# New rotation of the three transpose PSUM banks in the attention-pooling kernel

A Trainium2 kernel in raw Bass, reviewed for correctness before it was run.

## The reference

~~~python
import numpy as np
import jax
import jax.numpy as jnp
def _softmax(x, axis=-1):
    return jax.nn.softmax(x, axis=axis)
def _gelu(x):
    return jax.nn.gelu(x, approximate=True)
def _silu(x):
    return jax.nn.silu(x)
def _sigmoid(x):
    return jax.nn.sigmoid(x)
def _layernorm(x, axis=-1, eps=1e-05):
    m = jnp.mean(x, axis=axis, keepdims=True)
    v = jnp.var(x, axis=axis, keepdims=True)
    return (x - m) / jnp.sqrt(v + eps)
def _scatter_add(tgt, idx, src, axis=0):
    return tgt.at[idx].add(src)
def _segment_sum(src, seg, n):
    return jax.ops.segment_sum(src, seg, n)
kernel_name = 'mk_rec_standalone_d1_rec_r8_2bf238'
def setup_inputs(seed: int=0):
    np.random.seed(seed)
    _w = jnp.asarray
    def _rec_inputs():
        import jax
        import jax.numpy as jnp
        _rk = jax.random.key(seed)
        r_behavior_emb = -0.000161372 + 0.999968 * jax.random.normal(jax.random.fold_in(_rk, 1), (512, 200, 128), jnp.float32)
        r_candidate_emb = 0.00222621 + 0.99962 * jax.random.normal(jax.random.fold_in(_rk, 2), (512, 128), jnp.float32)
        return (r_behavior_emb, r_candidate_emb)
    r_behavior_emb, r_candidate_emb = _rec_inputs()
    def _L0_rec_setup():
        import jax, jax.numpy as jnp
        import numpy as np
        B, S, E = (512, 200, 128)
        ATT_H, MLP_H = (128, 256)
        def _glorot(key, shape):
            fan_in, fan_out = (shape[0], shape[1])
            lim = np.sqrt(6.0 / (fan_in + fan_out)).astype(np.float32)
            return jax.random.uniform(key, shape, jnp.float32, -lim, lim)
        key = jax.random.key(seed)
        ks = jax.random.split(key, 10)
        return {'behavior_emb': jax.random.normal(ks[0], (B, S, E), jnp.float32), 'candidate_emb': jax.random.normal(ks[1], (B, E), jnp.float32), 'fc1_w': _glorot(ks[2], (2 * E, ATT_H)), 'fc1_b': jnp.zeros((ATT_H,), jnp.float32), 'fc2_w': _glorot(ks[3], (ATT_H, 1)), 'fc2_b': jnp.zeros((1,), jnp.float32), 'mlp1_w': _glorot(ks[4], (2 * E, MLP_H)), 'mlp1_b': jnp.zeros((MLP_H,), jnp.float32), 'mlp2_w': _glorot(ks[5], (MLP_H, 1)), 'mlp2_b': jnp.zeros((1,), jnp.float32)}
    _L0_rec_all = _L0_rec_setup()
    _L0_rec_in = {k: v for k, v in _L0_rec_all.items() if k in ('fc1_w', 'fc1_b', 'fc2_w', 'fc2_b', 'mlp1_w', 'mlp1_b', 'mlp2_w', 'mlp2_b')}
    del _L0_rec_all
    return {'r_behavior_emb': r_behavior_emb, 'r_candidate_emb': r_candidate_emb, 'L0_rec_fc1_w': _L0_rec_in['fc1_w'], 'L0_rec_fc1_b': _L0_rec_in['fc1_b'], 'L0_rec_fc2_w': _L0_rec_in['fc2_w'], 'L0_rec_fc2_b': _L0_rec_in['fc2_b'], 'L0_rec_mlp1_w': _L0_rec_in['mlp1_w'], 'L0_rec_mlp1_b': _L0_rec_in['mlp1_b'], 'L0_rec_mlp2_w': _L0_rec_in['mlp2_w'], 'L0_rec_mlp2_b': _L0_rec_in['mlp2_b']}
def reference(r_behavior_emb, r_candidate_emb, L0_rec_fc1_w, L0_rec_fc1_b, L0_rec_fc2_w, L0_rec_fc2_b, L0_rec_mlp1_w, L0_rec_mlp1_b, L0_rec_mlp2_w, L0_rec_mlp2_b):
    import jax
    import jax.numpy as jnp
    def _L0_rec_ref(behavior_emb, candidate_emb, fc1_w, fc1_b, fc2_w, fc2_b, mlp1_w, mlp1_b, mlp2_w, mlp2_b):
        import jax, jax.numpy as jnp
        import numpy as np
        B, S, E = (512, 200, 128)
        ATT_H, MLP_H = (128, 256)
        def _glorot(key, shape):
            fan_in, fan_out = (shape[0], shape[1])
            lim = np.sqrt(6.0 / (fan_in + fan_out)).astype(np.float32)
            return jax.random.uniform(key, shape, jnp.float32, -lim, lim)
        W_b, W_c = (fc1_w[:E], fc1_w[E:])
        h = jax.nn.relu(jnp.einsum('bse,eh->bsh', behavior_emb, W_b) + (candidate_emb @ W_c)[:, None, :] + fc1_b)
        scores = jnp.einsum('bsh,h->bs', h, fc2_w[:, 0]) + fc2_b[0]
        attn = jax.nn.softmax(scores, axis=-1)
        user_interest = jnp.einsum('bse,bs->be', behavior_emb, attn)
        x = jnp.concatenate([user_interest, candidate_emb], axis=1)
        z = jax.nn.relu(x @ mlp1_w + mlp1_b)
        logit = (z @ mlp2_w + mlp2_b)[:, 0]
        return logit
    y = _L0_rec_ref(r_behavior_emb, r_candidate_emb, L0_rec_fc1_w, L0_rec_fc1_b, L0_rec_fc2_w, L0_rec_fc2_b, L0_rec_mlp1_w, L0_rec_mlp1_b, L0_rec_mlp2_w, L0_rec_mlp2_b)
    return y
_drawn_inputs = setup_inputs
def setup_inputs(seed=0):
    import zlib
    import numpy as np
    out = dict(_drawn_inputs(seed))
    spreads = {'L0_rec_fc1_b': (0.0, 0.8), 'L0_rec_mlp1_b': (0.0, 0.1)}
    factors = {}
    for name, (base, spread) in spreads.items():
        noise = np.random.default_rng([zlib.crc32(name.encode()), seed]).standard_normal(out[name].shape)
        drawn = base * np.exp(spread * noise) if base else spread * noise
        out[name] = jnp.asarray(drawn.astype(out[name].dtype))
    for name, factor in factors.items():
        out[name] = (out[name] * factor).astype(out[name].dtype)
    return out
~~~

## The kernel before

This version passed the check below.

~~~python
from contextlib import ExitStack
import concourse.bass as bass
from concourse import mybir
F32 = mybir.dt.float32
F32R = mybir.dt.float32r
ALU = mybir.AluOpType
ACT = mybir.ActivationFunctionType
AX = mybir.AxisListType
P = 128
PARTS = 8
GROUPS = [4, 4, 4, 4, 3, 3, 3]
NG = len(GROUPS)
STARTS = [sum(GROUPS[:k]) for k in range(NG)]
X_BUFS = 4
SCALAR_TILES = [5, 2, 2, 1, 1, 1, 0]
BY_SCALAR = sum(SCALAR_TILES)
BY_POOL = 21 - BY_SCALAR
SUMMED = 4
SPLIT_BUFS = 4
Z_BANKS = 3
Z_SHORT = (1, 27)
T_SHORT = (19, 21)
T_BANKS = 3
Q = 32
PIECES = 3
WARM_UP = 7
AHEAD = 3
LOW_AHEAD = 2
TAIL = 4
def rotation(n, short):
    count = X_BUFS * NG
    slots = list(range(n))
    for g in range(n, 2 * count):
        by_age = sorted(range(n), key=lambda b: max(i for i, used in enumerate(slots) if used == b))
        slots.append(by_age[1 if g % count in short else 0])
    assert slots[:count] == slots[count:]
    used = [next(d for d in range(1, count) if slots[count + g - d] == slots[g]) for g in range(count)]
    return slots[:count], used
ROTATION = {"split": rotation(SPLIT_BUFS, ()), "z": rotation(Z_BANKS, Z_SHORT), "xt": rotation(T_BANKS, T_SHORT)}
def slot(q, k, buffers):
    return ROTATION[buffers][0][q * NG + k]
def back(q, k, buffers):
    return ROTATION[buffers][1][q * NG + k]
FIRST_COLS = {"ident": P, "row_mask": 3 * P // PARTS, "fold": Q, "row_first": P // PARTS, "same_row": P,
              "w_b": P, "w_c": P, "b1": 1, "f2": 1, "b2": 1}
LATER_COLS = {"w_mlp": 4 * P, "b_mlp": 2, "w_out": 2, "b_out": 1}
def attention_pooling_kernel(nc, behavior, candidate, first, later, out):
    B, S, E = behavior.shape
    H = P
    assert E == P and S % PARTS == 0
    TILES = S // PARTS
    ROWS = P // PARTS
    CHUNKS = B // ROWS
    NB = B // P
    assert sum(GROUPS) == TILES and CHUNKS % X_BUFS == 0 and X_BUFS == 4
    RUN = (TILES + 1) // 2
    RUN_START = [0, TILES - RUN]
    FIRST_RUN_GROUPS = next(k for k in range(NG) if STARTS[k] >= RUN)
    PART_CHUNKS = [(0, CHUNKS - TAIL), (CHUNKS - TAIL, CHUNKS)]
    CAND_PARTS = [(0, 1), (1, NB)]
    DIRECT = BY_SCALAR + BY_POOL
    assert TILES - DIRECT == SUMMED == P // Q and STARTS[5] < DIRECT < STARTS[6]
    behavior_v = behavior.rearrange("(c r) (a t) e -> c (r a) (t e)", r=ROWS, a=PARTS)
    with ExitStack() as ctx:
        def sb(name, shape, dt=F32):
            return ctx.enter_context(nc.sbuf_tensor(name, shape, dt))
        def sem(name):
            return ctx.enter_context(nc.semaphore(name))
        x = [sb(f"x{i}", [P, TILES * E]) for i in range(X_BUFS)]
        xh = [sb(f"xh{i}", [P, 4 * P], F32R) for i in range(SPLIT_BUFS)]
        xl = [sb(f"xl{i}", [P, 4 * P], F32R) for i in range(SPLIT_BUFS)]
        hidden = [sb(f"hidden{i}", [P, TILES, P]) for i in range(2)]
        scores = [sb(f"scores{i}", [P, RUN * Q]) for i in range(2)]
        part_max = sb("part_max", [P, Q])
        part_max_t = sb("part_max_t", [P, Q])
        row_max_t = sb("row_max_t", [P, Q // PARTS])
        row_max_wide = sb("row_max_wide", [P, Q])
        row_max = sb("row_max", [P, Q])
        exp_bias = [sb(f"exp_bias{i}", [P, 1]) for i in range(2)]
        weights = [sb(f"weights{i}", [P, TILES]) for i in range(2)]
        weights_by_row = [sb(f"weights_by_row{i}", [P, TILES, 2 * ROWS]) for i in range(2)]
        weighted = [sb(f"weighted{i}", [P, DIRECT * E]) for i in range(2)]
        weight_sums = sb("weight_sums", [P, CHUNKS, 2])
        pooled4 = sb("pooled4", [P, P])
        pooled_t = sb("pooled_t", [P, B])
        cand = sb("cand", [P, NB, E])
        cand_t = sb("cand_t", [P, B])
        first_sb = sb("first_sb", [P, sum(FIRST_COLS.values())])
        later_sb = sb("later_sb", [P, sum(LATER_COLS.values())])
        def part_of(tile, cols, name):
            names = list(cols)
            at = sum(cols[n] for n in names[:names.index(name)])
            return tile[:, at:at + cols[name]]
        ident, row_mask, fold, row_first, same_row, w_b, w_c, b1, f2, b2 = (
            part_of(first_sb, FIRST_COLS, n) for n in FIRST_COLS)
        w_mlp, b_mlp, w_out, b_out = (part_of(later_sb, LATER_COLS, n) for n in LATER_COLS)
        w_mlp = w_mlp.rearrange("p (n h) -> p n h", n=2)
        pair_half = [slice(0, ROWS), slice(ROWS, 2 * ROWS)]
        pair_mask = [row_mask[:, ROWS:3 * ROWS], row_mask[:, 0:2 * ROWS]]
        row_mask = row_mask[:, ROWS:2 * ROWS]
        w_hi = sb("w_hi", [P, H], F32R)
        w_lo = sb("w_lo", [P, H], F32R)
        f2_col = sb("f2_col", [P, 2 * Q])
        ones = sb("ones", [P, P])
        neg_bias = sb("neg_bias", [P, B])
        neg_f2 = sb("neg_f2", [P, 1])
        bias_f2 = sb("bias_f2", [P, B])
        shift_sel = sb("shift_sel", [P, CHUNKS, ROWS])
        shift = sb("shift", [P, CHUNKS])
        sums = sb("sums", [P, CHUNKS])
        inv_sums = sb("inv_sums", [P, CHUNKS])
        inv_sel = sb("inv_sel", [P, CHUNKS, ROWS])
        pooled_n = sb("pooled_n", [P, B])
        z_all = sb("z_all", [P, 2, B])
        logit = sb("logit", [P, 2, B // (P // Q)])
        quarter = [(b - a) * ROWS // (P // Q) for a, b in PART_CHUNKS]
        xt_ps = [ctx.enter_context(nc.psum_tensor(f"xt_ps{i}", [P, 512], F32)) for i in range(T_BANKS)]
        z_ps = [ctx.enter_context(nc.psum_tensor(f"z_ps{i}", [P, 512], F32)) for i in range(Z_BANKS)]
        s_ps = ctx.enter_context(nc.psum_tensor("s_ps", [P, 512], F32))
        u_ps = ctx.enter_context(nc.psum_tensor("u_ps", [P, 512], F32))
        mlp_ps = [[xt_ps[0], xt_ps[2]], [s_ps, u_ps]]
        logit_ps = xt_ps[1]
        inverse_ps = [z_ps[0], z_ps[1]]
        last_pair_ps = z_ps[2]
        last = (X_BUFS - 1, NG - 1)
        pass
        x_piece = [sem(f"x_piece{i}") for i in range(PIECES)]
        x_loaded = [sem(f"x_loaded{i}") for i in range(X_BUFS)]
        x_rest_loaded = [sem(f"x_rest_loaded{i}") for i in range(X_BUFS)]
        first_loaded = sem("first_loaded")
        cand_loaded = [sem(f"cand_loaded{i}") for i in range(2)]
        later_loaded = sem("later_loaded")
        ones_made = sem("ones_made")
        f2_col_made = sem("f2_col_made")
        part_max_cleared = sem("part_max_cleared")
        w_hi_made = sem("w_hi_made")
        w_lo_made = sem("w_lo_made")
        cand_t_done = sem("cand_t_done")
        cand_t_copied = sem("cand_t_copied")
        bias_done = sem("bias_done")
        setup_step = sem("setup_step")
        neg_f2_made = sem("neg_f2_made")
        bias_f2_made = sem("bias_f2_made")
        shift_done = sem("shift_done")
        shift_made = sem("shift_made")
        transposed = sem("transposed")
        xh_made = sem("xh_made")
        xl_made = sem("xl_made")
        z_done = sem("z_done")
        hidden_made = sem("hidden_made")
        scores_done = sem("scores_done")
        softmax_step = sem("softmax_step")
        weights_made = sem("weights_made")
        scalar_weighted = sem("scalar_weighted")
        rows_cleared = sem("rows_cleared")
        pool_step = sem("pool_step")
        last_masked = sem("last_masked")
        pooled4_copied = sem("pooled4_copied")
        pooled_t_done = sem("pooled_t_done")
        u_free = sem("u_free")
        pooled_done = sem("pooled_done")
        mlp_step = sem("mlp_step")
        row_sums_done = sem("row_sums_done")
        inv_done = sem("inv_done")
        z_all_done = sem("z_all_done")
        z_all_relu = sem("z_all_relu")
        logit_done = sem("logit_done")
        logit_made = sem("logit_made")
        stored = sem("stored")
        SOFTMAX_STEPS = 7
        POOL_STEPS = 7
        OFFLOADED = CHUNKS - 2
        BIAS_STEP = 3
        SUM_STEP = (0, 4)
        SHIFT_STEP = (0, 5)
        FIRST = 3
        def periods(eng, body):
            for c in range(FIRST):
                body(c, c % X_BUFS, c)
            with eng.Fori(0, (CHUNKS - FIRST - 1) // X_BUFS) as turn:
                for j in range(FIRST, FIRST + X_BUFS):
                    body(turn * X_BUFS + j, j % X_BUFS, FIRST)
            body(CHUNKS - 1, (CHUNKS - 1) % X_BUFS, CHUNKS - 1)
        def hidden_view(buf, k):
            return hidden[buf][:, STARTS[k]:STARTS[k] + GROUPS[k], :].rearrange("p t (b s) -> p t b s", s=PARTS)
        def score_runs(buf):
            return scores[buf][:, :].rearrange("p (t r) -> p r t", r=Q)[:, 0:2, :]
        block = ctx.enter_context(nc.Block())
        @block.sync
        def _(sp):
            cuts = [0, *(STARTS[k] * E for k in range(1, PIECES + 1)), DIRECT * E, TILES * E]
            arrivals = [*x_piece, x_loaded[0], x_rest_loaded[0]]
            candidate_v = candidate.rearrange("(n p) e -> p n e", p=P)
            for i, arrived in enumerate(arrivals):
                sp.dma_start(x[0][:, cuts[i]:cuts[i + 1]], behavior_v[0, :, cuts[i]:cuts[i + 1]]).then_inc(arrived, 16)
                if i in (0, 2):
                    a, b = CAND_PARTS[i // 2]
                    sp.dma_start(cand[:, a:b, :], candidate_v[:, a:b, :]).then_inc(cand_loaded[i // 2], 16)
            cut = DIRECT * E
            for c in range(1, X_BUFS):
                if c == 2:
                    sp.dma_start(later_sb[:, :], later).then_inc(later_loaded, 16)
                sp.dma_start(x[c][:, 0:cut], behavior_v[c, :, 0:cut]).then_inc(x_loaded[c], 16)
                sp.dma_start(x[c][:, cut:], behavior_v[c, :, cut:]).then_inc(x_rest_loaded[c], 16)
            with sp.Fori(0, CHUNKS // X_BUFS - 1) as turn:
                for j in range(X_BUFS):
                    c = turn * X_BUFS + (X_BUFS + j)
                    sp.wait_ge(scalar_weighted, (c + (1 - X_BUFS)) * BY_SCALAR)
                    sp.wait_ge(pool_step, (c - X_BUFS) * POOL_STEPS + 2)
                    sp.dma_start(x[j][:, 0:cut], behavior_v[c, :, 0:cut]).then_inc(x_loaded[j], 16)
                    sp.wait_ge(pooled_done, c + (2 - X_BUFS))
                    sp.dma_start(x[j][:, cut:], behavior_v[c, :, cut:]).then_inc(x_rest_loaded[j], 16)
            for part, (a, b) in enumerate(PART_CHUNKS):
                sp.wait_ge(logit_made, part + 1)
                sp.dma_start(out[a * ROWS:b * ROWS].rearrange("(g n) -> g n", g=P // Q),
                             logit[0:P:Q, part, 0:quarter[part]]).then_inc(stored, 16)
            sp.wait_ge(stored, 2 * 16)
        @block.gpsimd
        def _(pool):
            nc.gpsimd.memset(ones[:, :], 1.0).then_inc(ones_made, 1)
            for buf in range(2):
                nc.gpsimd.memset(weights_by_row[buf][:, :, :], 0.0).then_inc(rows_cleared, 1)
            pool.wait_ge(rows_cleared, 2)
            pool.wait_ge(first_loaded, 16)
            def mask_weights(c, buf, a):
                n = TILES - a
                pool.wait_ge(weights_made, c * 2 + 2)
                if not (isinstance(c, int) and c == 0):
                    pool.wait_ge(pooled_done, c)
                nc.gpsimd.tensor_tensor(
                    weights_by_row[buf][:, a:TILES, pair_half[buf]],
                    weights[buf][:, a:TILES].unsqueeze(2).to_broadcast([P, n, ROWS]),
                    row_mask.unsqueeze(1).to_broadcast([P, n, ROWS]), ALU.mult).then_inc(pool_step, 1)
            def weight_rows(c, q):
                done = c * POOL_STEPS
                tiles = weighted[q % 2]
                mask_weights(c, q % 2, DIRECT)
                nc.gpsimd.tensor_tensor(
                    tiles[:, BY_SCALAR * E:DIRECT * E].rearrange("p (t e) -> p t e", e=E),
                    x[q][:, BY_SCALAR * E:DIRECT * E].rearrange("p (t e) -> p t e", e=E),
                    weights[q % 2][:, BY_SCALAR:DIRECT].unsqueeze(2).to_broadcast([P, BY_POOL, E]),
                    ALU.mult).then_inc(pool_step, 1)
                def add(to, of, n):
                    nc.gpsimd.tensor_tensor(tiles[:, to * E:(to + n) * E], tiles[:, to * E:(to + n) * E],
                                            tiles[:, of * E:(of + n) * E], ALU.add).then_inc(pool_step, 1)
                pool.wait_ge(pool_step, done + 2)
                add(BY_SCALAR, BY_SCALAR + 4, 4)
                pool.wait_ge(pool_step, done + 3)
                add(BY_SCALAR, BY_SCALAR + 8, 1)
                pool.wait_ge(scalar_weighted, c * BY_SCALAR + 8)
                add(0, 4, 4)
                pool.wait_ge(pool_step, done + 5)
                add(0, BY_SCALAR, 4)
                pool.wait_ge(scalar_weighted, c * BY_SCALAR + BY_SCALAR)
                pool.wait_ge(pool_step, done + 6)
                add(0, 8, 4)
            for c in range(2):
                weight_rows(c, c)
            with pool.Fori(0, (OFFLOADED - 2) // X_BUFS) as turn:
                for j in range(2, 2 + X_BUFS):
                    weight_rows(turn * X_BUFS + j, j % X_BUFS)
            mask_weights(OFFLOADED, OFFLOADED % 2, 0)
        @block.scalar
        def _(act):
            act.dma_start(first_sb[:, :], first).then_inc(first_loaded, 16)
            act.wait_ge(setup_step, 1)
            nc.scalar.copy(part_max[:, :], f2_col[:, 0:Q]).then_inc(part_max_cleared, 1)
            act.wait_ge(first_loaded, 16)
            nc.scalar.copy(w_hi[:, :], w_b).then_inc(w_hi_made, 1)
            nc.scalar.mul(neg_f2[:, :], f2, -1.0).then_inc(neg_f2_made, 1)
            def copy_candidates(part):
                a, b = CAND_PARTS[part]
                act.wait_ge(cand_t_done, part + 1)
                nc.scalar.copy(cand_t[:, a * P:b * P], s_ps[:, a * P:b * P]).then_inc(cand_t_copied, 1)
            def high_half(c, q, k, early):
                w = GROUPS[k] * P
                act.wait_ge(transposed, c * NG + (k + 1))
                if not early:
                    act.wait_ge(z_done, c * NG + (k + 1 - back(q, k, "split")))
                nc.scalar.copy(xh[slot(q, k, "split")][:, 0:w],
                               xt_ps[slot(q, k, "xt")][:, 0:w]).then_inc(xh_made, 1)
            def exponents(c, buf, early):
                act.wait_ge(softmax_step, c * SOFTMAX_STEPS + SOFTMAX_STEPS)
                if not early:
                    act.wait_ge(pool_step, (c - 2) * POOL_STEPS + 2)
                runs = score_runs(buf)
                nc.scalar.activation(weights[buf][:, 0:RUN], runs[:, 0, :], ACT.Exp, bias=exp_bias[buf][:, :],
                                     accum_out=weight_sums[:, c, 0:1]).then_inc(weights_made, 1)
                skip = 2 * RUN - TILES
                nc.scalar.activation(weights[buf][:, RUN:TILES], runs[:, 1, skip:RUN], ACT.Exp,
                                     bias=exp_bias[buf][:, :],
                                     accum_out=weight_sums[:, c, 1:2]).then_inc(weights_made, 1)
            def weight_tiles(c, q, a, b):
                if a == 0 and b > 0:
                    act.wait_ge(weights_made, c * 2 + 2)
                    if not (isinstance(c, int) and c == 0):
                        act.wait_ge(pooled_done, c)
                for t in range(a, b):
                    nc.scalar.mul(weighted[q % 2][:, t * E:(t + 1) * E], x[q][:, t * E:(t + 1) * E],
                                  weights[q % 2][:, t:t + 1]).then_inc(scalar_weighted, 1)
            def copy_pooled4(c, bank):
                act.wait_ge(pooled_done, c + 2)
                nc.scalar.copy(pooled4[:, :], bank[:, 0:P]).then_inc(pooled4_copied, 2)
            def copy_pooled_t(c, bank):
                act.wait_ge(pooled_t_done, c + 1)
                nc.scalar.copy(pooled_t[:, bass.ds((c - 1) * ROWS, 2 * ROWS)],
                               bank[:, P:P + 2 * ROWS]).then_inc(u_free, 2)
            def bias_times_f2():
                act.wait_ge(setup_step, 3)
                act.wait_ge(neg_f2_made, 1)
                nc.scalar.mul(bias_f2[:, :], neg_bias[:, :], neg_f2[:, :]).then_inc(bias_f2_made, 1)
            def relu(part, m):
                a, b = PART_CHUNKS[part]
                act.wait_ge(z_all_done, 2 * part + m + 1)
                nc.scalar.activation(z_all[:, m, a * ROWS:b * ROWS], mlp_ps[part][m][:, 0:(b - a) * ROWS], ACT.Relu,
                                     bias=b_mlp[:, m:m + 1]).then_inc(z_all_relu, 1)
            high_half(0, 0, 0, True)
            copy_candidates(0)
            high_half(0, 0, 1, True)
            high_half(0, 0, 2, True)
            def period(c, q, phase):
                for k in range(NG):
                    if phase == 0 and k == 0:
                        copy_candidates(1)
                    if k + AHEAD < NG:
                        high_half(c, q, k + AHEAD, phase == 0 and k + AHEAD < SPLIT_BUFS)
                    elif phase != CHUNKS - 1:
                        high_half(c + 1, (q + 1) % X_BUFS, k + AHEAD - NG, False)
                    if phase == 0 and k == 2:
                        bias_times_f2()
                    if k == 1 and phase >= 3 and (q - 3) % 2 == 1:
                        copy_pooled4(c - 3, u_ps)
                    if k == 4 and phase >= 3 and (q - 3) % 2 == 1:
                        copy_pooled_t(c - 3, u_ps)
                    if phase >= 2:
                        weight_tiles(c - 2, (q + 2) % X_BUFS, sum(SCALAR_TILES[:k]), sum(SCALAR_TILES[:k + 1]))
                    if k == 5 and phase >= 1:
                        exponents(c - 1, (q + 1) % 2, phase <= 2)
            periods(act, period)
            copy_pooled4(CHUNKS - 3, u_ps)
            copy_pooled_t(CHUNKS - 3, u_ps)
            exponents(CHUNKS - 1, (CHUNKS - 1) % 2, False)
            copy_pooled4(CHUNKS - 1, last_pair_ps)
            relu(0, 0)
            copy_pooled_t(CHUNKS - 1, last_pair_ps)
            relu(0, 1)
            relu(1, 0)
            relu(1, 1)
        @block.vector
        def _(dve):
            nc.vector.memset(f2_col[:, :], 0.0).then_inc(setup_step, 1)
            dve.wait_ge(first_loaded, 16)
            dve.wait_ge(setup_step, 1)
            nc.vector.tensor_copy(f2_col[:, Q:Q + 1], f2).then_inc(f2_col_made, 1)
            dve.wait_ge(w_hi_made, 1)
            nc.vector.tensor_tensor(w_lo[:, :], w_b, w_hi[:, :].bitcast(F32), ALU.subtract).then_inc(w_lo_made, 1)
            def negative_bias(part):
                a, b = (n * P for n in CAND_PARTS[part])
                dve.wait_ge(bias_done, part + 1)
                nc.vector.tensor_scalar(neg_bias[:, a:b], u_ps[:, a:b], b1, -1.0,
                                        ALU.add, ALU.mult).then_inc(setup_step, 1)
            def shifts():
                dve.wait_ge(shift_done, 1)
                nc.vector.tensor_tensor(shift_sel[:, :, :], u_ps[:, :].rearrange("p (c r) -> p c r", r=ROWS),
                                        row_mask.unsqueeze(1).to_broadcast([P, CHUNKS, ROWS]), ALU.mult).then_inc(u_free, 1)
                dve.wait_ge(u_free, 1)
                nc.vector.reduce_sum(shift[:, :], shift_sel[:, :, :], axis=AX.X).then_inc(setup_step, 1)
                dve.wait_ge(setup_step, 4)
                nc.vector.tensor_scalar(shift[:, :], shift[:, :], b2, None, ALU.add).then_inc(shift_made, 1)
            def low_half(c, q, k):
                w = GROUPS[k] * P
                h = xh[slot(q, k, "split")][:, 0:w]
                dve.wait_ge(xh_made, c * NG + (k + 1))
                nc.vector.tensor_tensor(xl[slot(q, k, "split")][:, 0:w], xt_ps[slot(q, k, "xt")][:, 0:w],
                                        h.bitcast(F32), ALU.subtract).then_inc(xl_made, 1)
            def biased_max(c, q, k, early):
                t = GROUPS[k]
                dve.wait_ge(z_done, c * NG + (k + 1))
                if k == 0 and not early:
                    dve.wait_ge(scores_done, c - 1)
                z = z_ps[slot(q, k, "z")][:, 0:t * P].rearrange("p (t b s) -> p t b s", b=ROWS, s=PARTS)
                nb = neg_bias[:, bass.ds(c * ROWS, ROWS)].unsqueeze(1).unsqueeze(3)
                nc.vector.tensor_tensor(hidden_view(q % 2, k), z, nb.to_broadcast([P, t, ROWS, PARTS]),
                                        ALU.max).then_inc(hidden_made, 1)
            def softmax(c, buf, step, early):
                done = c * SOFTMAX_STEPS + step
                if step == 0:
                    dve.wait_ge(scores_done, c + 1)
                    if not early:
                        dve.wait_ge(weights_made, c * 2 - 2)
                    op = nc.vector.transpose(scores[buf][:, :], s_ps[:, 0:RUN * Q])
                else:
                    dve.wait_ge(softmax_step, done)
                if step == 1:
                    if early:
                        dve.wait_ge(part_max_cleared, 1)
                    op = nc.vector.tensor_reduce(part_max[:, 0:1], score_runs(buf), axis=AX.XY, op=ALU.max)
                if step == 2:
                    op = nc.vector.transpose(part_max_t[:, :], part_max[:, :])
                if step == 3:
                    op = nc.vector.tensor_reduce(row_max_t[:, :], part_max_t[:, :].rearrange("p (b s) -> p b s", s=PARTS),
                                                 axis=AX.X, op=ALU.max)
                if step == 4:
                    op = nc.vector.tensor_copy(row_max_wide[:, :].rearrange("p (b s) -> p b s", s=PARTS),
                                               row_max_t[:, :].unsqueeze(2).to_broadcast([P, Q // PARTS, PARTS]))
                if step == 5:
                    op = nc.vector.transpose(row_max[:, :], row_max_wide[:, :])
                if step == 6:
                    own = shift[:, bass.ds(c, 1)]
                    op = nc.vector.scalar_tensor_tensor(exp_bias[buf][:, :], row_max[:, 0:1], own, own,
                                                        ALU.add, ALU.subtract, reverse1=True)
                op.then_inc(softmax_step, 1)
            def inverses(part, step):
                a, b = PART_CHUNKS[part]
                row_sums = inverse_ps[part]
                if step == 0:
                    dve.wait_ge(weights_made, 2 * b)
                    op = nc.vector.tensor_tensor(sums[:, a:b], weight_sums[:, a:b, 0], weight_sums[:, a:b, 1], ALU.add)
                if step == 1:
                    dve.wait_ge(row_sums_done, part + 1)
                    op = nc.vector.reciprocal(inv_sums[:, a:b], row_sums[:, 0:b - a])
                if step == 2:
                    dve.wait_ge(mlp_step, 4 * part + 2)
                    op = nc.vector.tensor_tensor(
                        inv_sel[:, a:b, :], inv_sums[:, a:b].unsqueeze(2).to_broadcast([P, b - a, ROWS]),
                        row_first.unsqueeze(1).to_broadcast([P, b - a, ROWS]), ALU.mult)
                op.then_inc(mlp_step, 1)
            def normalise(part):
                a, b = PART_CHUNKS[part]
                inv = inverse_ps[part]
                dve.wait_ge(inv_done, part + 1)
                dve.wait_ge(u_free, b + 1)
                nc.vector.tensor_tensor(pooled_n[:, a * ROWS:b * ROWS], inv[:, 0:(b - a) * ROWS],
                                        pooled_t[:, a * ROWS:b * ROWS], ALU.mult).then_inc(mlp_step, 1)
            low_half(0, 0, 0)
            low_half(0, 0, 1)
            negative_bias(0)
            dve.wait_ge(setup_step, 2)
            def period(c, q, phase):
                for k in range(NG):
                    if phase == 0 and k == BIAS_STEP:
                        negative_bias(1)
                    if k + LOW_AHEAD < NG:
                        low_half(c, q, k + LOW_AHEAD)
                    elif phase != CHUNKS - 1:
                        low_half(c + 1, (q + 1) % X_BUFS, k + LOW_AHEAD - NG)
                    if phase >= 1 and 1 <= k <= 4:
                        softmax(c - 1, (q + 1) % 2, 2 * (k - 1), phase <= 2)
                    biased_max(c, q, k, phase < 2)
                    if phase >= 1 and 1 <= k <= 3:
                        softmax(c - 1, (q + 1) % 2, 2 * (k - 1) + 1, phase <= 2)
                    if phase == SHIFT_STEP[0] and k == SHIFT_STEP[1]:
                        shifts()
                    if phase == CHUNKS - 1 and k == 4:
                        inverses(0, 0)
            periods(dve, period)
            last = CHUNKS - 1
            inverses(0, 1)
            inverses(0, 2)
            for step in range(SOFTMAX_STEPS):
                softmax(last, last % 2, step, False)
            normalise(0)
            def mask_last(run):
                a, b = [0, RUN, TILES][run:run + 2]
                buf = last % 2
                dve.wait_ge(weights_made, 2 * last + 1 + run)
                if run == 0:
                    dve.wait_ge(pooled_done, last)
                nc.vector.tensor_tensor(
                    weights_by_row[buf][:, a:b, pair_half[buf]],
                    weights[buf][:, a:b].unsqueeze(2).to_broadcast([P, b - a, ROWS]),
                    row_mask.unsqueeze(1).to_broadcast([P, b - a, ROWS]), ALU.mult).then_inc(last_masked, 1)
            mask_last(0)
            mask_last(1)
            for step in range(3):
                inverses(1, step)
            normalise(1)
            for part in range(2):
                dve.wait_ge(logit_done, part + 1)
                nc.vector.tensor_scalar(logit[:, part, 0:quarter[part]], logit_ps[:, 0:quarter[part]], b_out, None,
                                        ALU.add).then_inc(logit_made, 1)
        @block.tensor
        def _(pe):
            def transpose(c, q, k, loaded, early):
                if loaded is not None:
                    pe.wait_ge(loaded[0], loaded[1])
                if not early:
                    pe.wait_ge(xl_made, c * NG + (k + 1 - back(q, k, "xt")))
                for j in range(GROUPS[k]):
                    t = STARTS[k] + j
                    op = nc.tensor.transpose(xt_ps[slot(q, k, "xt")][:, j * P:(j + 1) * P],
                                             x[q][:, t * E:(t + 1) * E], ident)
                op.then_inc(transposed, 1)
            def products(c, q, k, early):
                w = GROUPS[k] * P
                s = slot(q, k, "split")
                z = z_ps[slot(q, k, "z")][:, 0:w]
                pe.wait_ge(xl_made, c * NG + (k + 1))
                if not early:
                    pe.wait_ge(hidden_made, c * NG + (k + 1 - back(q, k, "z")))
                nc.tensor.matmul(z, w_hi[:, :], xh[s][:, 0:w], start=True, stop=False)
                nc.tensor.matmul(z, w_lo[:, :], xh[s][:, 0:w], start=False, stop=False)
                nc.tensor.matmul(z, w_hi[:, :], xl[s][:, 0:w], start=False, stop=True).then_inc(z_done, 1)
            def score(c, buf, r, first):
                if first:
                    pe.wait_ge(f2_col_made, 1)
                pe.wait_ge(hidden_made, c * NG + (NG if r == 1 else FIRST_RUN_GROUPS))
                if r == 0 and not first:
                    pe.wait_ge(softmax_step, c * SOFTMAX_STEPS - (SOFTMAX_STEPS - 1))
                for g in range(P // Q):
                    op = nc.tensor.matmul(
                        s_ps[g * Q:(g + 1) * Q, 0:RUN * Q].rearrange("p (t s) -> p t s", s=Q),
                        f2_col[:, Q - r:2 * Q - r],
                        hidden[buf][:, RUN_START[r]:RUN_START[r] + RUN, g * Q:(g + 1) * Q],
                        start=(r == 0), stop=(r == 1), tile_position=(0, g * Q))
                if r == 1:
                    op.then_inc(scores_done, 1)
            def sum_tile(bank, g, weights_ap, rows_ap, start, stop):
                return nc.tensor.matmul(bank[g * Q:(g + 1) * Q, 0:P], weights_ap, rows_ap,
                                        start=start, stop=stop, tile_position=(0, g * Q))
            def weighted_sum(c, q):
                buf = q % 2
                pe.wait_ge(pool_step, c * POOL_STEPS + POOL_STEPS)
                if buf == 0:
                    pe.wait_ge(u_free, c + 1)
                for g in range(SUMMED):
                    t = DIRECT + g
                    sum_tile(u_ps, g, weights_by_row[buf][:, t, :], x[q][:, t * E:(t + 1) * E], buf == 0, False)
                for g in range(SUMMED):
                    op = sum_tile(u_ps, g, pair_mask[buf], weighted[buf][:, g * E:(g + 1) * E], False, buf == 1)
                op.then_inc(pooled_done, 1)
            def weighted_sum_alone(c):
                buf = c % 2
                if buf == 0:
                    pe.wait_ge(pool_step, OFFLOADED * POOL_STEPS + 1)
                    pe.wait_ge(hidden_made, CHUNKS * NG)
                for t in range(TILES):
                    if buf == 1 and t in (0, RUN):
                        pe.wait_ge(last_masked, 1 + (t == RUN))
                    op = sum_tile(last_pair_ps, t % SUMMED, weights_by_row[buf][:, t, :],
                                  x[c % X_BUFS][:, t * E:(t + 1) * E], buf == 0 and t < SUMMED,
                                  buf == 1 and t >= TILES - SUMMED)
                op.then_inc(pooled_done, 1)
            def transpose_sums(c, bank):
                pe.wait_ge(pooled4_copied, c + 1)
                nc.tensor.matmul(bank[:, P:P + 2 * ROWS], pooled4[:, :], fold, start=True,
                                 stop=True).then_inc(pooled_t_done, 2)
            def shift_sums():
                pe.wait_ge(bias_f2_made, 1)
                nc.tensor.matmul(u_ps[:, :], ones[:, :], bias_f2[:, :], start=True, stop=True).then_inc(shift_done, 1)
            def row_sums(part):
                a, b = PART_CHUNKS[part]
                pe.wait_ge(mlp_step, 4 * part + 1)
                nc.tensor.matmul(inverse_ps[part][:, 0:b - a], same_row, sums[:, a:b],
                                 start=True, stop=True).then_inc(row_sums_done, 1)
            def spread_inverses(part):
                a, b = PART_CHUNKS[part]
                pe.wait_ge(mlp_step, 4 * part + 3)
                nc.tensor.matmul(inverse_ps[part][:, 0:(b - a) * ROWS], ones[:, :],
                                 inv_sel[:, a:b, :].rearrange("p c r -> p (c r)"),
                                 start=True, stop=True).then_inc(inv_done, 1)
            def mlp_candidates(part, m):
                a, b = (n * ROWS for n in PART_CHUNKS[part])
                if part == 0 and m == 0:
                    pe.wait_ge(later_loaded, 16)
                if part == 1 and m == 0:
                    pe.wait_ge(softmax_step, (CHUNKS - 1) * SOFTMAX_STEPS + 1)
                if part == 1 and m == 1:
                    pe.wait_ge(u_free, OFFLOADED + 1)
                nc.tensor.matmul(mlp_ps[part][m][:, 0:b - a], w_mlp[:, 1, m * P:(m + 1) * P], cand_t[:, a:b],
                                 start=True, stop=False)
            def mlp_pooled(part, m):
                a, b = (n * ROWS for n in PART_CHUNKS[part])
                pe.wait_ge(mlp_step, 4 * part + 4)
                nc.tensor.matmul(mlp_ps[part][m][:, 0:b - a], w_mlp[:, 0, m * P:(m + 1) * P], pooled_n[:, a:b],
                                 start=False, stop=True).then_inc(z_all_done, 1)
            def logits(part):
                if part == 1:
                    pe.wait_ge(logit_made, 1)
                for m in range(2):
                    pe.wait_ge(z_all_relu, 2 * part + m + 1)
                    for g in range(P // Q):
                        op = nc.tensor.matmul(logit_ps[g * Q:g * Q + 1, 0:quarter[part]], w_out[:, m:m + 1],
                                              z_all[:, m, bass.ds(PART_CHUNKS[part][0] * ROWS + g * quarter[part],
                                                                  quarter[part])],
                                              start=(m == 0), stop=(m == 1), tile_position=(0, g * Q))
                op.then_inc(logit_done, 1)
            def transpose_candidates(part):
                a, b = CAND_PARTS[part]
                pe.wait_ge(cand_loaded[part], 16)
                for n in range(a, b):
                    op = nc.tensor.transpose(s_ps[:, n * P:(n + 1) * P], cand[:, n, :], ident)
                op.then_inc(cand_t_done, 1)
            def bias_products(part):
                a, b = (n * P for n in CAND_PARTS[part])
                pe.wait_ge(cand_t_copied, part + 1)
                if part > 0:
                    pe.wait_ge(setup_step, 2)
                nc.tensor.matmul(u_ps[:, a:b], w_c, cand_t[:, a:b], start=True, stop=True).then_inc(bias_done, 1)
            pe.wait_ge(ones_made, 1)
            for n in range(WARM_UP):
                op = nc.tensor.matmul(z_ps[0][:, 0:P], ones[:, :], ones[:, :], start=True, stop=True)
            op.then_inc(pooled_done, 1)
            pe.wait_ge(first_loaded, 16)
            transpose(0, 0, 0, (x_piece[0], 16), True)
            transpose_candidates(0)
            transpose(0, 0, 1, (x_piece[1], 16), True)
            bias_products(0)
            transpose(0, 0, 2, (x_piece[2], 16), True)
            pe.wait_ge(w_lo_made, 1)
            def loads(c, q):
                return (c + (X_BUFS - q)) * (16 // X_BUFS)
            def transpose_ahead(c, q, k, phase):
                if k + AHEAD < NG:
                    arrived = None
                    if phase == 0 and k == 0:
                        arrived = (x_loaded[0], 16)
                    if k + AHEAD == 5:
                        arrived = (x_rest_loaded[q], loads(c, q))
                    transpose(c, q, k + AHEAD, arrived, False)
                elif phase != CHUNKS - 1:
                    nq = (q + 1) % X_BUFS
                    transpose(c + 1, nq, k + AHEAD - NG,
                              (x_loaded[nq], loads(c + 1, nq)) if k == NG - AHEAD else None, False)
            def period(c, q, phase):
                for k in range(NG):
                    products(c, q, k, phase == 0 and k < Z_BANKS)
                    late = False
                    if not late:
                        transpose_ahead(c, q, k, phase)
                    if k == 0 and phase >= 3:
                        weighted_sum(c - 3, (q + 1) % X_BUFS)
                    if k == 0 and phase >= 1:
                        score(c - 1, (q + 1) % 2, 1, False)
                    if k == 5:
                        score(c, q % 2, 0, phase == 0)
                    if late:
                        transpose_ahead(c, q, k, phase)
                    if k == 3 and phase >= 3 and (q - 3) % 2 == 1:
                        transpose_sums(c - 3, u_ps)
                    if k == 4 and phase == CHUNKS - 1:
                        mlp_candidates(0, 0)
                    if phase == 0 and k == 0:
                        transpose_candidates(1)
                    if phase == 0 and k == 1:
                        bias_products(1)
                    if phase == SUM_STEP[0] and k == SUM_STEP[1]:
                        shift_sums()
                    if phase == CHUNKS - 1 and k == 5:
                        row_sums(0)
            periods(pe, period)
            last = CHUNKS - 1
            mlp_candidates(0, 1)
            weighted_sum(last - 2, (last - 2) % X_BUFS)
            score(last, last % 2, 1, False)
            spread_inverses(0)
            transpose_sums(last - 2, u_ps)
            mlp_candidates(1, 0)
            weighted_sum_alone(last - 1)
            mlp_candidates(1, 1)
            weighted_sum_alone(last)
            row_sums(1)
            mlp_pooled(0, 0)
            transpose_sums(last, last_pair_ps)
            spread_inverses(1)
            mlp_pooled(0, 1)
            for m in range(2):
                mlp_pooled(1, m)
            logits(0)
            logits(1)
def layout_constants():
    import numpy as np
    p = np.arange(P)[:, None]
    rows = np.arange(P // PARTS)[None, :]
    row_mask = p // PARTS == rows
    zeros = np.zeros_like(row_mask)
    each = [p == p.T, np.concatenate([zeros, row_mask, zeros], axis=1), p % Q == np.arange(Q)[None, :],
            row_mask & (p % PARTS == 0), p // PARTS == p.T // PARTS]
    return [m.astype(np.float32) for m in each]
def kernel(r_behavior_emb, r_candidate_emb, L0_rec_fc1_w, L0_rec_fc1_b, L0_rec_fc2_w, L0_rec_fc2_b,
           L0_rec_mlp1_w, L0_rec_mlp1_b, L0_rec_mlp2_w, L0_rec_mlp2_b):
    import numpy as np
    import concourse.bacc as bacc
    from concourse.bass_utils import run_bass_kernel_spmd
    def column(v):
        v = np.asarray(v).reshape(-1)
        return np.broadcast_to(v, (P, 1)) if v.size == 1 else v.reshape(-1, P).T
    fc1_w, mlp1_w = np.asarray(L0_rec_fc1_w), np.asarray(L0_rec_mlp1_w)
    first = np.concatenate([*layout_constants(), fc1_w[:P], fc1_w[P:], column(L0_rec_fc1_b),
                            column(L0_rec_fc2_w), column(L0_rec_fc2_b)], axis=1)
    later = np.concatenate([mlp1_w[:P], mlp1_w[P:], column(L0_rec_mlp1_b), column(L0_rec_mlp2_w),
                            column(L0_rec_mlp2_b)], axis=1)
    arrays = {"behavior": r_behavior_emb, "candidate": r_candidate_emb, "first": first, "later": later}
    arrays = {f"in_{name}": np.ascontiguousarray(a) for name, a in arrays.items()}
    nc = bacc.Bacc("TRN2", target_bir_lowering=False, num_devices=1)
    args = [nc.dram_tensor(name, a.shape, mybir.dt.from_np(a.dtype), kind="ExternalInput").ap()
            for name, a in arrays.items()]
    args.append(nc.dram_tensor("out_logit", (r_behavior_emb.shape[0],), F32, kind="ExternalOutput").ap())
    attention_pooling_kernel(nc, *args)
    r = run_bass_kernel_spmd(nc, [arrays], core_ids=[0])
    return r.results[0]["out_logit"]
~~~

## The change

The kernel pushes 28 tile groups per four chunks through three transpose banks. Since 28 is not a multiple of three, two groups per turn take the second-oldest bank so that the pattern repeats. This version moves those two groups to positions 0 and 26, so that the early bank reuse falls around the boundary of the four-chunk turn. The bank index and reuse distance still come from `rotation`, so transposes, high halves and low halves follow the new table.

~~~diff
--- before.py
+++ after.py
@@ -18,9 +18,9 @@
 SUMMED = 4
 SPLIT_BUFS = 4
 Z_BANKS = 3
 Z_SHORT = (1, 27)
-T_SHORT = (19, 21)
+T_SHORT = (0, 26)
 T_BANKS = 3
 Q = 32
 PIECES = 3
 WARM_UP = 7
~~~

## The check

The check is the build for the chip, then a run in the instruction-level simulator with its race detector on. The run must end, and the outputs must be finite and agree with the reference within bounds. The ways it can end:

A. it passes
B. a data race: two accesses to the same memory (SBUF, PSUM or DRAM) that nothing orders, a PSUM bank conflict among them
C. a semaphore race: a wait that different increments can meet, or an increment or clear that is not ordered with a wait and can change what the wait sees
D. deadlock or hang: instructions wait on each other for ever, whether the build finds the cycle, the simulator stops, or the run times out
E. NaN or inf turns up in an output or on the way
F. wrong values: finite, but they differ from the reference by more than the check allows
G. a read of memory that was never written or still holds another tile's data, or an access out of bounds
H. the build refuses the kernel: no space, an operand or instruction that the hardware rules do not allow, or a check of the builder such as low-precision accumulation
I. the chip stops the program with an error

## The review, before the run

**New table.** `rotation(3, (0, 26))` starts with 0, 1, 2.
- Groups 3 to 25 take `g % 3`, so 23, 24, 25 take banks 2, 0, 1.
- At 26 the age order is (2, 0, 1), and the short pick gives bank 0. Group 27 takes bank 2.
- At 28 the order is (1, 0, 2), and the short pick gives bank 0. Groups 29 and 30 take 1 and 2, and the age order is again (0, 1, 2).

The assert `slots[:count] == slots[count:]` holds. The distances are 2 at groups 0 and 26, 4 at groups 1 and 27, and 3 elsewhere.

**Steady-state reuse: safe.** A transpose waits for `xl_made` at `c * NG + (k + 1 - back(q, k, "xt"))`. That is the low half of the bank's previous group. `low_half` itself waits for `xh_made`, so both readers are finished. Group 28 waits for 27 increments (group 26) and group 29 waits for 26 (group 25). Both are right.

**First trips: safe.** Groups 0 to 2 of chunk 0 are `early`. Group 3 waits for one increment.

**Deadlock: none found.** A distance of 2 makes the transpose of g+3, issued after products of g, wait for the low half of g+1. The vector engine issues that at its step g-1, before `biased_max` of g-1. It needs the high half of g+1, and earlier products and earlier scores.

**Split and z buffers: unchanged.** `high_half` waits for `z_done` by the "split" distance, and products wait for `hidden_made` by the "z" distance. `xl_made` still has one producer, in order.

**Second use of the transpose banks: the least trusted place.** `mlp_ps = [[xt_ps[0], xt_ps[2]], [s_ps, u_ps]]` and `logit_ps = xt_ps[1]` name banks by fixed number. The tail therefore depends on which group uses each bank last.
- In the last period c = 31 and q = 3, so its groups are table entries 21 to 27.
- With the old (19, 21), entries 22 to 27 were 0, 1, 2, 0, 1, 2. Bank 0 was last used at entry 25 (k = 4).
- Now entries 25, 26, 27 are 1, 0, 2. Bank 0 is last used at entry 26 (k = 5).

The tensor engine runs `if k == 4 and phase == CHUNKS - 1: mlp_candidates(0, 0)` directly after `products` for k = 4. That call writes `xt_ps[0][:, 0:448]` with `start=True`.
- Its only wait is `later_loaded`.
- The preceding products waited for `xl_made >= 31*7+5`, which covers k = 4 and not k = 5.
- Their other wait, `hidden_made`, covers k = 1 of this chunk (distance 3).
- `transpose_sums` at k = 3 is not issued in this period, because `(q - 3) % 2` is 0. It adds no ordering.

The transpose for k = 5 was issued at PE step 2 into `xt_ps[0][:, 0:384]`. Its readers are `high_half` on the scalar engine and `low_half` on the vector engine, where it is issued at step 3. The first tensor-engine wait covering them is in `products` for k = 5, after the MLP write.

Nothing orders that write against either read. They touch the same bytes of the same bank. If the write lands first, the last chunk's tiles 25 to 27 are split from MLP partial sums. The Trainium skill's PSUM page also counts a matmul write against another engine's read of one bank and quadrant as a collision.

**Other tail banks: safe.** `mlp_candidates(0, 1)` uses bank 2, last used at entry 27, and runs after products of k = 6 have waited for that low half. `logit_ps` uses bank 1, last used at entry 25.

**Shapes, numerics, space:** unchanged.

A: 6%, B: 87%, C: 1%, D: 1%, E: 0.5%, F: 3%, G: 0.5%, H: 0.5%, I: 0.5%.

Forecast: B

## The result

The version failed with a data race.

~~~text
PsumBankConflict: PSUM bank conflict (core 0): PE WRITE(xt_ps0) and the earlier Activation READ(xt_ps0) both use PSUM bank 0, partitions 0-31, and nothing orders them: the earlier instruction is Activation instruction #673 and engine PE is only synchronized with Activation instructions through #670. Two engines may not access one 2048-byte PSUM bank within the same 32-partition quadrant at the same time, reads included and whether or not their bytes overlap (here partitions 0-127 on Activation and 0-127 on PE): the bank is one single-ported RAM per partition and the hardware does not arbitrate. On trn2 the NEFF runs to completion and NRT reports TRAINIUM_NC_ERROR_TYPE_PSUM_COLLISION (NRT_EXEC_COMPLETED_WITH_ERR, code 1004), a colliding read can return corrupted data and a colliding Activation or DVE write is mostly dropped; measured for every pairing of a PE write, an Activation read or write and a DVE read or write in one block, clean across quadrants and across banks. Order the two with a semaphore wait, or put them on different banks. (neuron-cc's scheduler fences such pairs, in a pass concourse does not run; Tile serializes the accesses to each PSUM bank.)
Prior Instruction I-852 : ACT TensorCopy wait:S[z_done]>=219 out=[dt.float32r@xh2_set:[[512, 128], [1, 384]]] in=[dt.float32@xt_ps0_set:[[512, 128], [1, 384]]]  update:S[xh_made]++1
Current Instruction I-2273 :  PE Matmult wait:S[later_loaded]>=16 out=[dt.float32@xt_ps0_set:[[512, 128], [1, 448]]] in=[dt.float32@cand_t_set:[[512, 128], [1, 448]], dt.float32@later_sb_set+256:[[517, 128], [1, 128]]] start_tensor_calc=True stop_tensor_calc=False tile_size=(128, 128) tile_position=(0, 0) 
~~~

## The repair

A later version passed the same check. Against the failing version:

~~~diff
--- before.py
+++ after.py
@@ -19,7 +19,7 @@
 SPLIT_BUFS = 4
 Z_BANKS = 3
 Z_SHORT = (1, 27)
-T_SHORT = (0, 26)
+T_SHORT = (5, 7)
 T_BANKS = 3
 Q = 32
 PIECES = 3
@@ -118,12 +118,13 @@
         z_ps = [ctx.enter_context(nc.psum_tensor(f"z_ps{i}", [P, 512], F32)) for i in range(Z_BANKS)]
         s_ps = ctx.enter_context(nc.psum_tensor("s_ps", [P, 512], F32))
         u_ps = ctx.enter_context(nc.psum_tensor("u_ps", [P, 512], F32))
-        mlp_ps = [[xt_ps[0], xt_ps[2]], [s_ps, u_ps]]
-        logit_ps = xt_ps[1]
-        inverse_ps = [z_ps[0], z_ps[1]]
-        last_pair_ps = z_ps[2]
-        last = (X_BUFS - 1, NG - 1)
-        pass
+        last_xt = [slot(X_BUFS - 1, k, "xt") for k in range(NG)]
+        last_z = [slot(X_BUFS - 1, k, "z") for k in range(NG)]
+        mlp_ps = [[xt_ps[last_xt[4]], xt_ps[last_xt[5]]], [s_ps, u_ps]]
+        logit_ps = xt_ps[last_xt[6]]
+        inverse_ps = [z_ps[last_z[3]], z_ps[last_z[6]]]
+        last_pair_ps = z_ps[last_z[5]]
+        assert len(set(last_xt[4:7])) == 3 and last_z[3] not in last_z[4:7] and last_z[5] != last_z[6]
         x_piece = [sem(f"x_piece{i}") for i in range(PIECES)]
         x_loaded = [sem(f"x_loaded{i}") for i in range(X_BUFS)]
         x_rest_loaded = [sem(f"x_rest_loaded{i}") for i in range(X_BUFS)]
@@ -610,32 +611,26 @@
             pe.wait_ge(w_lo_made, 1)
             def loads(c, q):
                 return (c + (X_BUFS - q)) * (16 // X_BUFS)
-            def transpose_ahead(c, q, k, phase):
-                if k + AHEAD < NG:
-                    arrived = None
-                    if phase == 0 and k == 0:
-                        arrived = (x_loaded[0], 16)
-                    if k + AHEAD == 5:
-                        arrived = (x_rest_loaded[q], loads(c, q))
-                    transpose(c, q, k + AHEAD, arrived, False)
-                elif phase != CHUNKS - 1:
-                    nq = (q + 1) % X_BUFS
-                    transpose(c + 1, nq, k + AHEAD - NG,
-                              (x_loaded[nq], loads(c + 1, nq)) if k == NG - AHEAD else None, False)
             def period(c, q, phase):
                 for k in range(NG):
                     products(c, q, k, phase == 0 and k < Z_BANKS)
-                    late = False
-                    if not late:
-                        transpose_ahead(c, q, k, phase)
+                    if k + AHEAD < NG:
+                        arrived = None
+                        if phase == 0 and k == 0:
+                            arrived = (x_loaded[0], 16)
+                        if k + AHEAD == 5:
+                            arrived = (x_rest_loaded[q], loads(c, q))
+                        transpose(c, q, k + AHEAD, arrived, False)
+                    elif phase != CHUNKS - 1:
+                        nq = (q + 1) % X_BUFS
+                        transpose(c + 1, nq, k + AHEAD - NG,
+                                  (x_loaded[nq], loads(c + 1, nq)) if k == NG - AHEAD else None, False)
                     if k == 0 and phase >= 3:
                         weighted_sum(c - 3, (q + 1) % X_BUFS)
                     if k == 0 and phase >= 1:
                         score(c - 1, (q + 1) % 2, 1, False)
                     if k == 5:
                         score(c, q % 2, 0, phase == 0)
-                    if late:
-                        transpose_ahead(c, q, k, phase)
                     if k == 3 and phase >= 3 and (q - 3) % 2 == 1:
                         transpose_sums(c - 3, u_ps)
                     if k == 4 and phase == CHUNKS - 1:
~~~

## Which parts matter

Each of these was run through the same check:

- only the part of the repair at lines 22 to 22 (from `T_SHORT = (0, 26)`) of the failing version: passed the check
- only the part of the repair at lines 121 to 126 (from `mlp_ps = [[xt_ps[0], xt_ps[2]], [s_ps, u_ps]]`) of the failing version: passed the check
- only the part of the repair at lines 637 to 638 (from `if late:`) of the failing version: failed with a data race, as before

## Why

The fault lies between two places that both decide who owns a transpose bank. One is the rotation table built from `T_SHORT`. The other is the fixed choice `mlp_ps = [[xt_ps[0], xt_ps[2]], [s_ps, u_ps]]`. The change edited only the first.

In the last chunk c = 31 and q = 3, so its seven groups are table entries 21 to 27. With `(19, 21)` the last three entries are banks 0, 1, 2, and bank 0 is last used by group k = 4. With `(0, 26)` they are banks 1, 0, 2, and bank 0 is last used by k = 5.

The tensor engine calls `mlp_candidates(0, 0)` at `if k == 4 and phase == CHUNKS - 1:`. That matmul writes columns 0 to 447 of `xt_ps[0]`, and its own wait is only `pe.wait_ge(later_loaded, 16)`. The preceding `products` waited for `xl_made` at 31*7+5 = 222, which covers the readers of k = 4 and nothing of k = 5. No transpose is issued at that step, because k + AHEAD is 7 and the phase is the last. So no further wait comes in between.

The tool's message matches this count. The Activation read waits for `z_done` at 219, and 217 + (5 + 1) - 4 = 219, so it is the `high_half` of k = 5. It writes `xh2` (26 % 4 = 2) and reads 384 columns, three tiles.

In Activation order the `high_half` of k = 4 is followed by two `weight_tiles` multiplications (`SCALAR_TILES[1]` is 2), then by the `high_half` of k = 5. That is the step from #670 to #673. The matmul's 448 columns are 28 chunks of 16 rows. Its wait on `later_loaded` and its output in `xt_ps0` identify it as `mlp_candidates(0, 0)`.

Two parts of the repair each remove the fault, and the runs show both passing alone.

- `T_SHORT = (5, 7)` gives entries 25, 26, 27 the banks 0, 1, 2 again. Bank 0 is then free after k = 4, and the existing `xl_made` wait orders its readers before the MLP write.
- `mlp_ps = [[xt_ps[last_xt[4]], xt_ps[last_xt[5]]], [s_ps, u_ps]]` reads the bank from the table. With `(0, 26)` it gives bank 1 to the first MLP product, bank 0 to the second and bank 2 to the logits.

Both are cures, since a real wait now stands between read and write. The second is the sturdier one: its assert on `last_xt[4:7]` rejects a table in which the bank of k = 4 is used again by k = 5 or 6. In that part the z banks come out as before (0, 1 and 2), so those lines change nothing here.

Removing `late` and inlining `transpose_ahead` does not matter. `late` is always `False`, and the inlined code is the body of `transpose_ahead` unchanged. Of this part only the removal of the two lines from `if late:` was run alone, and it failed as before.

The evidence does not settle whether the failing version's numbers would have been wrong. It also does not show whether the Vector engine's `low_half` read of the same bank, unordered by the same count, would have been reported next.

## On a chip

Possibly yes: the Trainium skill's PSUM page says that a tensor-engine write overlapping a ScalarE access of one bank and quadrant raises `PSUM_COLLISION`, is not arbitrated, and can give the reader wrong data. If the MLP write landed first, the code shows that the split would take MLP partial sums for transposed tiles. Whether the two meet in time on a chip is not shown.

## The review in hindsight

The review was right, and the deciding step was to ask which group uses each bank last before the tail takes it over: "Bank 0 is last used at entry 26 (k = 5)." It then set that against the only count that could order the write: "The preceding products waited for `xl_made >= 31*7+5`, which covers k = 4 and not k = 5." It also ruled out `hidden_made` and `transpose_sums` as hidden sources of ordering. The tool names the same write and the Activation read of the pair of reads it listed.

There is one real slip. "the last chunk's tiles 25 to 27 are split from MLP partial sums" confuses table entries with tiles. A chunk has 25 tiles, numbered 0 to 24. `STARTS[5]` is 4 + 4 + 4 + 4 + 3 = 19, so group k = 5 holds tiles 19 to 21. The slip does not touch the argument about ordering.

## What to carry to other kernels

When a rotation or slot table changes, checking that steady-state reuse waits follow the table is not enough. Look for code that names a buffer by a fixed number, above all at the end of a kernel where banks get a second use. For each such bank, find the last group that uses it under the new table and check that a wait before the new write covers that group's readers. Deriving the bank from the table, with an assert on the property the tail needs, removes the dependence on one layout.
